# Cross-attention loop schedule: placing the shared misc PSUM bank's users and the max-score chunks over the twelve steps of an iteration

A Trainium2 kernel in raw Bass, reviewed for correctness before it was run.

## The reference

~~~python
import numpy as np
import jax
import jax.numpy as jnp
def _softmax(x, axis=-1):
    return jax.nn.softmax(x, axis=axis)
def _gelu(x):
    return jax.nn.gelu(x, approximate=True)
def _silu(x):
    return jax.nn.silu(x)
def _sigmoid(x):
    return jax.nn.sigmoid(x)
def _layernorm(x, axis=-1, eps=1e-05):
    m = jnp.mean(x, axis=axis, keepdims=True)
    v = jnp.var(x, axis=axis, keepdims=True)
    return (x - m) / jnp.sqrt(v + eps)
def _scatter_add(tgt, idx, src, axis=0):
    return tgt.at[idx].add(src)
def _segment_sum(src, seg, n):
    return jax.ops.segment_sum(src, seg, n)
kernel_name = 'mk_decoder_postln_d1_seqx_r8_0e14db'
def setup_inputs(seed: int=0):
    np.random.seed(seed)
    _w = jnp.asarray
    def _rec_inputs():
        import jax
        import jax.numpy as jnp
        _rk = jax.random.key(seed)
        x = 7.22e-05 + 1 * jax.random.normal(jax.random.fold_in(_rk, 1), (32, 56, 128), jnp.float32)
        _lenS = 56 - jax.random.randint(jax.random.fold_in(_rk, 7), (32,), 0, max(1, 56 // 4) + 1, jnp.int32)
        _lenS2 = 1500 - jax.random.randint(jax.random.fold_in(_rk, 8), (32,), 0, max(1, 1500 // 4) + 1, jnp.int32)
        _ctx_1024P = jax.random.normal(jax.random.fold_in(_rk, 11), (32, 16, 128), jnp.float32)
        _ctx_1024c = jax.random.dirichlet(jax.random.fold_in(_rk, 511), 0.3 * jnp.ones((16,), jnp.float32), (32, 1500))
        _ctx_1024t = jnp.einsum('bsk,bkd->bsd', _ctx_1024c, _ctx_1024P)
        _ctx_1024t = _ctx_1024t * jax.lax.rsqrt(jnp.mean(jnp.square(_ctx_1024t)) + 1e-12) * 0.953939
        ctx_1024 = 4.13588e-05 + 0.999923 * (_ctx_1024t + 0.3 * jax.random.normal(jax.random.fold_in(_rk, 611), (32, 1500, 128), jnp.float32))
        return (x, ctx_1024)
    x, ctx_1024 = _rec_inputs()
    def _L0_attn_setup():
        import jax, jax.numpy as jnp
        import numpy as np
        B, T, C = (8, 256, 128)
        key = jax.random.key(seed)
        ks = jax.random.split(key, 5)
        s_in = 1.0 / np.sqrt(C)
        s3 = 1.0 / np.sqrt(3 * C)
        return {'x': jax.random.normal(ks[0], (B, T, C), dtype=jnp.float32), 'w_attn': jax.random.normal(ks[1], (C, 3 * C), dtype=jnp.float32) * s_in, 'b_attn': jnp.zeros((3 * C,), dtype=jnp.float32), 'w_proj': jax.random.normal(ks[2], (C, C), dtype=jnp.float32) * s_in, 'b_proj': jnp.zeros((C,), dtype=jnp.float32)}
    _L0_attn_all = _L0_attn_setup()
    _L0_attn_in = {k: v for k, v in _L0_attn_all.items() if k in ('w_attn', 'b_attn', 'w_proj', 'b_proj')}
    del _L0_attn_all
    def _L0_xattn_setup():
        import math
        import jax, jax.numpy as jnp
        import numpy as np
        NUM_BUCKETS = 32
        MAX_DISTANCE = 128
        NUM_HEADS = 16
        def _relative_position_bucket_bidirectional(relative_position):
            nb = NUM_BUCKETS // 2
            buckets = (relative_position > 0).astype(jnp.int32) * nb
            rp = jnp.abs(relative_position)
            max_exact = nb // 2
            is_small = rp < max_exact
            rp_safe = jnp.maximum(rp, 1)
            large = max_exact + (jnp.log(rp_safe.astype(jnp.float32) / max_exact) / math.log(MAX_DISTANCE / max_exact) * (nb - max_exact)).astype(jnp.int32)
            large = jnp.minimum(large, nb - 1)
            return buckets + jnp.where(is_small, rp, large)
        def compute_bias(rel_bias, tgt_len, src_len):
            ctx = jnp.arange(tgt_len)[:, None]
            mem = jnp.arange(src_len)[None, :]
            buckets = _relative_position_bucket_bidirectional(mem - ctx)
            values = rel_bias[buckets]
            return jnp.transpose(values, (2, 0, 1))[None]
        key = jax.random.key(seed)
        ks = jax.random.split(key, 7)
        B, S, D = (4, 256, 128)
        s = 1.0 / math.sqrt(D)
        return {'query_states': jax.random.normal(ks[0], (B, S, D), jnp.float32), 'key_value_states': jax.random.normal(ks[1], (B, S, D), jnp.float32), 'wq': jax.random.normal(ks[2], (D, D), jnp.float32) * s, 'wk': jax.random.normal(ks[3], (D, D), jnp.float32) * s, 'wv': jax.random.normal(ks[4], (D, D), jnp.float32) * s, 'wo': jax.random.normal(ks[5], (D, D), jnp.float32) * s, 'rel_bias': jax.random.normal(ks[6], (NUM_BUCKETS, NUM_HEADS), jnp.float32)}
    _L0_xattn_all = _L0_xattn_setup()
    _L0_xattn_in = {k: v for k, v in _L0_xattn_all.items() if k in ('wq', 'wk', 'wv', 'wo', 'rel_bias')}
    del _L0_xattn_all
    def _L0_ffn_setup():
        import jax, jax.numpy as jnp
        import numpy as np
        D_IN, D_HID = (128, 512)
        def _ternary(key, shape):
            return jax.random.randint(key, shape, -1, 2).astype(jnp.float32)
        def _tlin(x, w, s):
            return jnp.einsum('bsi,oi->bso', x, w) * s
        key = jax.random.key(seed)
        ks = jax.random.split(key, 12)
        inv = lambda fan: 1.0 / np.sqrt(fan).astype(np.float32)
        return {'x': jax.random.normal(ks[0], (4, 256, D_IN), dtype=jnp.float32), 'w1_w': _ternary(ks[1], (D_HID, D_IN)), 'w1_s': jax.random.uniform(ks[2], (D_HID,), dtype=jnp.float32) * inv(D_IN), 'w2_w': _ternary(ks[3], (D_HID, D_IN)), 'w2_s': jax.random.uniform(ks[4], (D_HID,), dtype=jnp.float32) * inv(D_IN), 'h1_w': _ternary(ks[5], (D_HID, D_HID)), 'h1_s': jax.random.uniform(ks[6], (D_HID,), dtype=jnp.float32) * inv(D_HID), 'h2_w': _ternary(ks[7], (D_HID, D_HID)), 'h2_s': jax.random.uniform(ks[8], (D_HID,), dtype=jnp.float32) * inv(D_HID), 'w3_w': _ternary(ks[9], (D_IN, D_HID)), 'w3_s': jax.random.uniform(ks[10], (D_IN,), dtype=jnp.float32) * inv(D_HID)}
    _L0_ffn_all = _L0_ffn_setup()
    _L0_ffn_in = {k: v for k, v in _L0_ffn_all.items() if k in ('w1_w', 'w1_s', 'w2_w', 'w2_s', 'h1_w', 'h1_s', 'h2_w', 'h2_s', 'w3_w', 'w3_s')}
    del _L0_ffn_all
    return {'x': x, 'ctx_1024': ctx_1024, 'L0_attn_w_attn': _L0_attn_in['w_attn'], 'L0_attn_b_attn': _L0_attn_in['b_attn'], 'L0_attn_w_proj': _L0_attn_in['w_proj'], 'L0_attn_b_proj': _L0_attn_in['b_proj'], 'L0_xattn_wq': _L0_xattn_in['wq'], 'L0_xattn_wk': _L0_xattn_in['wk'], 'L0_xattn_wv': _L0_xattn_in['wv'], 'L0_xattn_wo': _L0_xattn_in['wo'], 'L0_xattn_rel_bias': _L0_xattn_in['rel_bias'], 'L0_ffn_w1_w': _L0_ffn_in['w1_w'], 'L0_ffn_w1_s': _L0_ffn_in['w1_s'], 'L0_ffn_w2_w': _L0_ffn_in['w2_w'], 'L0_ffn_w2_s': _L0_ffn_in['w2_s'], 'L0_ffn_h1_w': _L0_ffn_in['h1_w'], 'L0_ffn_h1_s': _L0_ffn_in['h1_s'], 'L0_ffn_h2_w': _L0_ffn_in['h2_w'], 'L0_ffn_h2_s': _L0_ffn_in['h2_s'], 'L0_ffn_w3_w': _L0_ffn_in['w3_w'], 'L0_ffn_w3_s': _L0_ffn_in['w3_s']}
def reference(x, ctx_1024, L0_attn_w_attn, L0_attn_b_attn, L0_attn_w_proj, L0_attn_b_proj, L0_xattn_wq, L0_xattn_wk, L0_xattn_wv, L0_xattn_wo, L0_xattn_rel_bias, L0_ffn_w1_w, L0_ffn_w1_s, L0_ffn_w2_w, L0_ffn_w2_s, L0_ffn_h1_w, L0_ffn_h1_s, L0_ffn_h2_w, L0_ffn_h2_s, L0_ffn_w3_w, L0_ffn_w3_s):
    import jax
    import jax.numpy as jnp
    def _L0_attn_ref(x, w_attn, b_attn, w_proj, b_proj):
        import jax, jax.numpy as jnp
        import numpy as np
        B, T, C = (8, 256, 128)
        Bv, Tv, Cv = x.shape
        qkv = x @ w_attn + b_attn
        q, k, v = jnp.split(qkv, 3, axis=-1)
        mask = jnp.where(jnp.tril(jnp.ones((Tv, Tv), dtype=jnp.bool_)), 0.0, -10000000000.0)
        attn = jnp.einsum('btc,bsc->bts', q, k) / jnp.sqrt(jnp.float32(Cv)) + mask
        attn = jax.nn.softmax(attn, axis=-1)
        out = jnp.einsum('bts,bsc->btc', attn, v)
        return out @ w_proj + b_proj
    def _L0_xattn_ref(query_states, key_value_states, wq, wk, wv, wo, rel_bias):
        import math
        import jax, jax.numpy as jnp
        import numpy as np
        NUM_BUCKETS = 32
        MAX_DISTANCE = 128
        NUM_HEADS = 16
        def _relative_position_bucket_bidirectional(relative_position):
            nb = NUM_BUCKETS // 2
            buckets = (relative_position > 0).astype(jnp.int32) * nb
            rp = jnp.abs(relative_position)
            max_exact = nb // 2
            is_small = rp < max_exact
            rp_safe = jnp.maximum(rp, 1)
            large = max_exact + (jnp.log(rp_safe.astype(jnp.float32) / max_exact) / math.log(MAX_DISTANCE / max_exact) * (nb - max_exact)).astype(jnp.int32)
            large = jnp.minimum(large, nb - 1)
            return buckets + jnp.where(is_small, rp, large)
        def compute_bias(rel_bias, tgt_len, src_len):
            ctx = jnp.arange(tgt_len)[:, None]
            mem = jnp.arange(src_len)[None, :]
            buckets = _relative_position_bucket_bidirectional(mem - ctx)
            values = rel_bias[buckets]
            return jnp.transpose(values, (2, 0, 1))[None]
        B, T, D = query_states.shape
        S = key_value_states.shape[1]
        H = NUM_HEADS
        dh = D // H
        def shape(x, L):
            return jnp.transpose(x.reshape(B, L, H, dh), (0, 2, 1, 3))
        q = shape(query_states @ wq, T)
        k = shape(key_value_states @ wk, S)
        v = shape(key_value_states @ wv, S)
        bias = compute_bias(rel_bias, T, S)
        scores = jnp.einsum('bhtd,bhsd->bhts', q, k) + bias
        weights = jax.nn.softmax(scores, axis=-1)
        attn = jnp.einsum('bhts,bhsd->bhtd', weights, v)
        attn = jnp.transpose(attn, (0, 2, 1, 3)).reshape(B, T, D)
        return attn @ wo
    def _L0_ffn_ref(x, w1_w, w1_s, w2_w, w2_s, h1_w, h1_s, h2_w, h2_s, w3_w, w3_s):
        import jax, jax.numpy as jnp
        import numpy as np
        D_IN, D_HID = (128, 512)
        def _ternary(key, shape):
            return jax.random.randint(key, shape, -1, 2).astype(jnp.float32)
        def _tlin(x, w, s):
            return jnp.einsum('bsi,oi->bso', x, w) * s
        h = jax.nn.silu(_tlin(x, w1_w, w1_s)) * _tlin(x, w2_w, w2_s)
        h = jax.nn.gelu(_tlin(h, h1_w, h1_s), approximate=False)
        h = jax.nn.gelu(_tlin(h, h2_w, h2_s), approximate=False)
        return _tlin(h, w3_w, w3_s)
    x = _layernorm(x + _L0_attn_ref(x, L0_attn_w_attn, L0_attn_b_attn, L0_attn_w_proj, L0_attn_b_proj), axis=-1)
    x = _layernorm(x + _L0_xattn_ref(x, ctx_1024, L0_xattn_wq, L0_xattn_wk, L0_xattn_wv, L0_xattn_wo, L0_xattn_rel_bias), axis=-1)
    x = _layernorm(x + _L0_ffn_ref(x, L0_ffn_w1_w, L0_ffn_w1_s, L0_ffn_w2_w, L0_ffn_w2_s, L0_ffn_h1_w, L0_ffn_h1_s, L0_ffn_h2_w, L0_ffn_h2_s, L0_ffn_w3_w, L0_ffn_w3_s), axis=-1)
    return x
_drawn_inputs = setup_inputs
def setup_inputs(seed=0):
    import zlib
    import numpy as np
    out = dict(_drawn_inputs(seed))
    spreads = {'L0_attn_b_attn': (0.0, 0.1), 'L0_attn_b_proj': (0.0, 0.1)}
    factors = {'L0_ffn_w1_w': 8.0,
     'L0_ffn_w1_s': 8.0,
     'L0_ffn_w2_w': 8.0,
     'L0_ffn_w2_s': 8.0,
     'L0_ffn_h1_w': 8.0,
     'L0_ffn_h1_s': 8.0,
     'L0_ffn_h2_w': 8.0,
     'L0_ffn_h2_s': 8.0,
     'L0_ffn_w3_w': 8.0,
     'L0_ffn_w3_s': 8.0}
    for name, (base, spread) in spreads.items():
        noise = np.random.default_rng([zlib.crc32(name.encode()), seed]).standard_normal(out[name].shape)
        drawn = base * np.exp(spread * noise) if base else spread * noise
        out[name] = jnp.asarray(drawn.astype(out[name].dtype))
    for name, factor in factors.items():
        out[name] = (out[name] * factor).astype(out[name].dtype)
    return out
~~~

## The kernel before

This version passed the check below.

Parts that the change does not touch are left out, as marked.

~~~python
from contextlib import ExitStack
import numpy as np
import concourse.bass as bass
from concourse import mybir
F32 = mybir.dt.float32
BF16 = mybir.dt.bfloat16
ALU = mybir.AluOpType
ACT = mybir.ActivationFunctionType
AX = mybir.AxisListType
B, T, C, S = 32, 56, 128, 1500
H, DH = 16, 8
HID = 512
P = 128
EPS = 1e-5
TOK = B * T
GB = 8
NG = B // GB
GT = GB * T
TT = 2 * T
NTG = GT // TT
PAIRS = H // 2
SLOTS = 6
KPART = (0, 1, 2, 0, 1, 0)
QPART = (0, 0, 0, 1, 1, 2)
STEP = SLOTS + 1
LANES = 2 * DH
M_ROW = STEP * LANES - 1
AUG = M_ROW + 3
HT = H * T
HALF = HT // 2
ST = -(-S // P)
CH = 500
NCH = S // CH
BOUND = (0, S - 2 * 512, S - 512, S)
FIRST_CH = BOUND[1]
RING = 3
SA_K = 2
SPARE = 2
Q_LOAD = 16 * SLOTS
BODY = 6
HEAD_START = 8
NEAR = 146
URANGE = NEAR + T - 1
VG = 6
A_COLS, B_COLS = 3 * T, 2 * T
PIECES = 5
E_RING = 4
ST_BANKS, MAX_BANKS = 3, 3
MASKED = -10000000000.0
LOWEST = -3.0e38
TWO_ONES = float(np.array([0x3F803F80], np.uint32).view(np.float32)[0])
def st_rows(j):
    return min(P, S - j * P)
class Shared:
    pass
def stack_rows(slot, first=0, lanes=LANES):
    return slice(STEP * first + slot, STEP * (first + lanes - 1) + slot + 1, STEP)
def stack_k(sp, d, m, u, signal, part=None):
    r = u % RING
# ... lines 60 to 86 left out
def self_attention_block(nc, d, m):
    with ExitStack() as ctx:
        sem = lambda n: ctx.enter_context(nc.semaphore("sa_" + n))
        sb = lambda n, sh, dt=F32: ctx.enter_context(nc.sbuf_tensor(n, sh, dt))
# ... lines 91 to 110 left out
        ps = ctx.enter_context(nc.psum_tensor("sa_ps", [P, 8, 512], F32))
# ... lines 112 to 122 left out
        K_AT, K_BANK = {1: 0, 5: 1}, (6, 2)
        NEAR_AT = {7: 0, 8: 1}
# ... lines 125 to 131 left out
        NIN, NLD = 16 * 4, 16 * 5
# ... lines 133 to 205 left out
        def _(pe):
            pe.wait_ge(s_ur, 32)
            nc.tensor.matmul(ps[0:H, 5, 0:URANGE], rel[:, :], onehot[:, :], start=True, stop=True).then_inc(s_u, 1)
            for g, st in schedule((5, 1, 3, 4, 0, 2, 6)):
# ... lines 210 to 261 left out
                if st == 2:
                    pe.wait_ge(s_p, g + 1)
                    if g:
                        pe.wait_ge(s_pte, g)
                    else:
                        pe.wait_ge(s_ue, 1)
                    for b in range(GB):
                        mm = nc.tensor.transpose(ps[0:T, 5, b * T:(b + 1) * T], sc[:, g, b, :], m.ident[0:T, 0:T])
                    mm.then_inc(s_pt, 1)
                if st == 3:
                    pe.wait_ge(s_pte, g + 1)
                    pe.wait_ge(s_ve, g + 1)
                    if g:
                        pe.wait_ge(s_oe, g)
                    else:
                        pe.wait_ge(s_kf, 3)
                    for b in range(GB):
# ... lines 279 to 420 left out
def feed_forward(nc, d, m, ctx, ps, ca):
    KC = HID // P
    sem = lambda n: ctx.enter_context(nc.semaphore("ff_" + n))
    sb = lambda n, sh, dt=F32: ctx.enter_context(nc.sbuf_tensor(n, sh, dt))
# ... lines 425 to 430 left out
    LAST = RING * PAIRS * S // 2
# ... lines 432 to 445 left out
    NLD = 16 * 10
    f = Shared()
    BANKS = 6
# ... lines 449 to 452 left out
    Y_BANK, T_BANK = (0, 1, 2, 1), 0
# ... lines 454 to 480 left out
    def constants(pool):
        nc.gpsimd.memset(eps[:, :], EPS).then_inc(s_eps, 1)
    def project(pe, g):
        if g == 0:
            pe.wait_ge(m.s_wo, 16)
            pe.wait_ge(m.s_mr, B * PAIRS * NCH)
        if g == 3:
            pe.wait_ge(s_ye, 2)
        pe.wait_ge(ca.s_xh, 2 * GB * (g + 1))
        for i in range(NTG):
            t0 = g * GT + i * TT
            for k in range(2):
                mm = nc.tensor.matmul(ps[0:TT, Y_BANK[g], i * C:(i + 1) * C], m.xh[:, k, t0:t0 + TT],
                                      m.wo[:, k, :], start=(k == 0), stop=(k == 1))
        mm.then_inc(s_y, 1)
    def tensor(pe):
        def transposes(g):
            pe.wait_ge(s_x2, g + 1)
            if g:
                pe.wait_ge(s_te, g)
            for i in range(NTG):
                mm = nc.tensor.transpose(ps[:, T_BANK, i * TT:(i + 1) * TT], x2[:, g, i, :], m.ident[0:TT, 0:TT])
            mm.then_inc(s_t, 1)
        def product(n):
            kind, g, o, w = items[n]
            free(pe, n)
            if kind == "in":
                pe.wait_ge(s_te, g + 1)
                mm = nc.tensor.matmul(ps[:, bank(n), 0:GT], (w1, w2)[w][:, o * P:(o + 1) * P], x2t[:, g, :],
                                      start=True, stop=True)
            else:
                weights, src, s = (h1, ha, s_u) if kind == "h1" else (h2, hb, s_h1)
                pe.wait_ge(s, (g + 1) * KC)
                for k in range(KC):
                    mm = nc.tensor.matmul(ps[:, bank(n), 0:GT], weights[:, k, o * P:(o + 1) * P], src[:, k, g, :],
                                          start=(k == 0), stop=(k == KC - 1))
            mm.then_inc(s_mm, 1)
        def output(g):
            pe.wait_ge(s_h2, (g + 1) * KC)
            if g >= 2:
                pe.wait_ge(s_y3e, g - 1)
            for i in range(NTG):
                for k in range(KC):
                    mm = nc.tensor.matmul(ps[0:TT, g % 2, i * C:(i + 1) * C], ha[:, k, g, i * TT:(i + 1) * TT],
                                          w3[:, k, :], start=(k == 0), stop=(k == KC - 1))
            mm.then_inc(s_y3, 1)
        transposes(0)
        pe.wait_ge(s_ld, NLD)
        for g in range(NG):
            for n in range(2 * KC * g, 2 * KC * (g + 1)):
                product(n)
                if n == 2 * KC * g + KC and g + 1 < NG:
                    transposes(g + 1)
            if g == 0:
                project(pe, 3)
        for n in range(2 * KC * NG, 3 * KC * NG):
            product(n)
        for g in range(NG):
            for n in range(KC * (3 * NG + g), KC * (3 * NG + g + 1)):
                product(n)
            if g:
                output(g - 1)
        output(NG - 1)
    def deviation(act, g, last=0):
        if (g, last) == (0, 0):
            act.wait_ge(s_eps, 1)
        act.wait_ge(s_var, last + g + 1)
        nc.scalar.activation(sd[:, g, :], mv[:, g, :, 1], ACT.Sqrt, bias=eps[:, 0:1]).then_inc(s_sd, 1)
    def scalar(act):
        def transposed(g):
            act.wait_ge(s_t, g + 1)
            nc.scalar.copy(x2t[:, g, :], ps[:, T_BANK, 0:GT]).then_inc(s_te, 1)
        transposed(0)
        act.wait_ge(s_ld, NLD)
        for g in range(NG):
            for o in range(KC):
                n = number["in", g, o, 0]
                act.wait_ge(s_mm, n + 1)
                if g * KC + o >= 2:
                    act.wait_ge(s_u, g * KC + o - 1)
                nc.scalar.activation(gate[:, o % 2, :], ps[:, bank(n), 0:GT], ACT.Silu,
                                     scale=scales[:, 0, o:o + 1]).then_inc(s_g, 1)
                if o == KC // 2 and g + 1 < NG:
                    transposed(g + 1)
            if g + 2 < NG:
                deviation(act, g + 2)
        for kind, row, dst, s in (("h1", 2, hb, s_h1), ("h2", 3, ha, s_h2)):
            for g in range(NG):
                for o in range(KC):
                    n = number[kind, g, o, 0]
                    act.wait_ge(s_mm, n + 1)
                    nc.scalar.activation(dst[:, o, g, :], ps[:, bank(n), 0:GT], ACT.Gelu,
                                         scale=scales[:, row, o:o + 1]).then_inc(s, 1)
                if kind == "h2" and g:
                    deviation(act, g - 1, NG)
        deviation(act, NG - 1, NG)
    count = [0]
    def link(dve, ins):
        count[0] += 1
        ins.then_inc(s_ch, 1)
        dve.wait_ge(s_ch, count[0])
    def residual(dve, g):
        dve.wait_ge(s_y, g + 1)
        nc.vector.tensor_tensor(res[:, g, :, :].rearrange("p i c -> p (i c)"), ps[0:TT, Y_BANK[g], :],
                                res[:, g, :, :].rearrange("p i c -> p (i c)"), ALU.add).then_inc(s_ye, 1)
        dve.wait_ge(s_ye, g + 1)
    def moments(dve, g):
        for i in range(NTG):
            ins = nc.vector.bn_stats(stats[:, g, i, :], res[:, g, i, :])
        link(dve, ins)
        for i in range(NTG):
            ins = nc.vector.bn_aggr(mv[:, g, i, :], stats[:, g, i, :])
        ins.then_inc(s_var, 1)
    def scaled(dve, g, dst, done, last=0):
        dve.wait_ge(s_sd, last + g + 1)
        link(dve, nc.vector.reciprocal(rstd[:, g, :], sd[:, g, :]))
        for i in range(NTG):
            ins = nc.vector.tensor_scalar(dst[:, g, i, :], res[:, g, i, :], mv[:, g, i, 0:1],
                                          rstd[:, g, i:i + 1], ALU.subtract, ALU.mult)
        ins.then_inc(done, 1)
    def vector(dve):
        dve.wait_ge(s_ld, NLD)
        for g in range(NG):
            for o in range(KC):
                n = number["in", g, o, 1]
                dve.wait_ge(s_mm, n + 1)
                dve.wait_ge(s_g, g * KC + o + 1)
                nc.vector.scalar_tensor_tensor(out=ha[:, o, g, :], in0=ps[:, bank(n), 0:GT],
                                               scalar=scales[:, 1, o:o + 1], in1=gate[:, o % 2, :],
                                               op0=ALU.mult, op1=ALU.mult).then_inc(s_u, 1)
            if g == 1:
                residual(dve, 3)
            if g + 2 < NG:
                moments(dve, g + 2)
                scaled(dve, g + 2, x2, s_x2)
        for g in range(NG):
            dve.wait_ge(s_y3, g + 1)
            nc.vector.tensor_tensor(y3[:, g % 2, :, :], ps[0:TT, g % 2, :].rearrange("p (i c) -> p i c", i=NTG),
                                    s3[:, :].unsqueeze(1).broadcast_to([TT, NTG, C]), ALU.mult).then_inc(s_y3e, 1)
            dve.wait_ge(s_y3e, g + 1)
            link(dve, nc.vector.tensor_tensor(res[:, g, :, :], y3[:, g % 2, :, :], x2[:, g, :, :], ALU.add))
            moments(dve, g)
            scaled(dve, g, res, s_o, NG)
    f.loads, f.stores, f.constants, f.project, f.tensor = loads, stores, constants, project, tensor
    f.deviation, f.scalar, f.residual, f.moments, f.vector = deviation, scalar, residual, moments, vector
    f.scaled = lambda dve, g: scaled(dve, g, x2, s_x2)
    return f
def cross_attention_and_feed_forward_block(nc, d, m):
    with ExitStack() as ctx:
        sem = lambda n: ctx.enter_context(nc.semaphore("ca_" + n))
        sb = lambda n, sh, dt=F32: ctx.enter_context(nc.sbuf_tensor(n, sh, dt))
        wk, wv, sel, ctxt = m.wk, m.wv, m.sel, m.ctxt
        k_left, kpart = sb("k_left", [C, S]), sb("kpart", [C, 3, S], BF16)
        e_sb = sb("e_sb", [P, E_RING, HT])
        nm3, nmp, ident_b = sb("nm3", [TT, 3, PAIRS], BF16), sb("nmp", [3 * PAIRS, TT], BF16), sb("ident_b", [TT, TT], BF16)
        x_sb, den, rec = sb("x_sb", [P, PIECES * T]), sb("den", [P, PIECES * T]), sb("rec", [P, PIECES * T])
        own, x_own = sb("own", [P, PIECES]), sb("x_own", [P, PIECES * T])
        ps = ctx.enter_context(nc.psum_tensor("ps", [P, 8, 512], F32))
        max_ps, st_ps, pv_ps, misc = ps[:, 0:3, :], ps[:, 3:6, :], ps[:, 6, :], ps[:, 7, :]
        nm_ps = pv_ps[:, 512 - 2 * PAIRS:512].rearrange("q (i p) -> q i p", i=2)
        s_own = sem("own")
        s_ctx = m.s_ctx
        s_kw, s_q = [sem(f"kw{i}") for i in range(3)], [sem(f"q{r}") for r in range(RING)]
        s_md = [sem(f"md{r}") for r in range(2)]
        s_mx, s_mr = m.s_mx, m.s_mr
        s_st, s_kp, s_vp, s_nt, s_pv, s_dn = (sem(n) for n in ("st", "kp", "vp", "nt", "pv", "dn"))
        s_kf, s_ve, s_ex, s_xr, s_nr, s_dr = (sem(n) for n in ("kf", "ve", "ex", "xr", "nr", "dr"))
        s_kr, s_k3, s_ro, s_n0, s_n1, s_n2, s_ib = (sem(n) for n in ("kr", "k3", "ro", "n0", "n1", "n2", "ib"))
        s_nb, s_nm, s_rc, s_xo, s_xh, s_kz = (sem(n) for n in ("nb", "nm", "rc", "xo", "xh", "kz"))
        ca = Shared()
        ca.s_xr, ca.s_dr, ca.s_xh, ca.kpart = s_xr, s_dr, s_xh, kpart
        f = feed_forward(nc, d, m, ctx, ps, ca)
        block = ctx.enter_context(nc.Block())
        def batch(g, u):
            return BODY * g + u
        def run(iteration):
            def whole(eng):
                for b in range(FIRST, B + 1):
                    iteration(0, b)
            return whole
        def filled(g, n, ring, step):
            return BODY // ring * step * g + step * (n // ring + 1)
        def later(g, n):
            return SA_K <= n < B
        def wait(eng, s, v):
            if not isinstance(v, int) or v > 0:
                eng.wait_ge(s, v)
        def live(g, n):
            return not isinstance(g, int) or 0 <= n < B
        FIRST = -2
        M0 = ST - HEAD_START // 2
        CHUNKS = PAIRS * NCH
        PROJECT = {(B - 1, 2): 0, (B - 1, 4): 1, (B, 1): 2}
        PAIRED = ST // 2
        NMT = M0 + 1
        MISC = {8: ("v", 0, 2), NMT: ("nmt", 0, 1), 10: ("v", 1, 2), 0: ("k", 0, 3), 1: ("v", 2, 1),
                3: ("k", 1, 3), 5: ("k", 2, 3), 7: ("den", 0, -1)}
        LATE, AT_ONCE = (1, 3, 5), (0, 2)
        NM, REC_A, REC_B, XH = M0 - 1, 8, 9, 11
        def max_items(g, u, j):
            for i in range(2):
                lag, n = (1, 2 * (j + ST - M0) + i) if j < M0 else (2, 2 * (j - M0) + i)
                if live(g, u + lag):
                    yield lag, n, n // PAIRS, n % PAIRS
        def max_order(g, u, j):
            items = list(max_items(g, u, j))
            if j == ST - 1:
                return items[:1]
            if j == 0:
                return [(lag - 1, n, c, p) for lag, n, c, p in list(max_items(g, u - 1, ST - 1))[1:]] + items
            return items
        def reduce_order(g, u, j):
            if j == 0:
                return max_order(g, u, 0)[:-1]
            return (max_order(g, u, 0)[-1:] if j == 1 else []) + max_order(g, u, j)
        def misc_user(g, u, j):
            user = MISC.get(j)
            if (u, j) == (FIRST + 1, 0):
                user = None
            if (u, j) == (FIRST + 1, 2):
                user = ("k", 0, 3)
            return user if user and (later if user[0] == "k" else live)(g, u + user[2]) else None
        def misc_free(pe, g, u, j):
            for back in range(1, 4 * ST):
                uu, jj = u + (j - back) // ST, (j - back) % ST
                user = misc_user(g, uu, jj)
                if user:
                    kind, part, lag = user
                    n = batch(g, uu + lag)
                    if kind == "k":
                        pe.wait_ge(s_kf, 3 * (n - SA_K) + part + 1)
                    elif kind == "v":
                        pe.wait_ge(s_ve, 3 * n + part + 1)
                    else:
                        pe.wait_ge(s_dr if kind == "den" else s_nr, n + 1)
                    return
        @block.tensor
        def _(pe):
            def scores(g, u, j):
                if j == 0:
                    pe.wait_ge(s_md[u % 2], filled(g, u, 2, 16))
                K = st_rows(j)
                for h in range(2):
                    w = 2 * (batch(g, u) * ST + j) + h
                    wait(pe, s_ex, w - ST_BANKS + 1)
                    for p in range(4):
                        mm = nc.tensor.matmul(st_ps[0:K, w % ST_BANKS, p * TT:(p + 1) * TT],
                                              m.kst[0:AUG, u % RING, 4 * h + p, j * P:j * P + K],
                                              m.qst[0:AUG, u % RING, 4 * h + p, :],
                                              start=True, stop=True)
                    mm.then_inc(s_st, 1)
            def max_chunk(g, u, item):
                lag, n, c, p = item
                r = (u + lag) % RING
                if n == 0:
                    if later(g, u + lag):
                        pe.wait_ge(s_q[r], filled(g, u + lag - SA_K, RING, Q_LOAD))
                    else:
                        pe.wait_ge(m.s_ql[r], Q_LOAD)
                    pe.wait_ge(m.s_kl[r], filled(g, u + lag, RING, 96))
                wait(pe, s_mr, batch(g, u + lag) * CHUNKS + n - MAX_BANKS + 1)
                max_scores(nc, m, max_ps[:, n % MAX_BANKS, :], r, c, p).then_inc(s_mx, 1)
            def value_pair(g, u, t):
                n = batch(g, u)
                wait(pe, s_ex, 2 * (n * ST + t + 2))
                if t == 0:
                    wait(pe, s_xr, n)
                    wait(pe, s_ve, 3 * n + 3)
                for j in (t, t + 1):
                    K = st_rows(j)
                    for q in range(4):
                        nc.tensor.matmul(pv_ps[32 * q:32 * q + 32, 0:A_COLS],
                                         m.vals[0:K, u % 2, j, 32 * q:32 * q + 32],
                                         e_sb[0:K, j % E_RING, q * A_COLS:(q + 1) * A_COLS],
                                         start=(j == 0), stop=(j == ST - 1), skip_group_check=True)
                for j in (t, t + 1):
                    K = st_rows(j)
                    for i in range(2):
                        q = i + 2 * (j % 2)
                        off = 4 * A_COLS + i * B_COLS
                        mm = nc.tensor.matmul(pv_ps[32 * q:32 * q + 32, A_COLS:A_COLS + B_COLS],
                                              m.vals[0:K, u % 2, j, 32 * (4 + i):32 * (5 + i)],
                                              e_sb[0:K, j % E_RING, off:off + B_COLS],
                                              start=False, stop=(j >= ST - 2), skip_group_check=True)
                mm.then_inc(s_pv, 1)
            def iteration(g, u):
                for j in range(ST):
                    if live(g, u):
                        scores(g, u, j)
                    chunks = max_order(g, u, j)
                    if chunks:
                        max_chunk(g, u, chunks[0])
                    if j == NMT and live(g, u + 1):
                        pe.wait_ge(s_nm, batch(g, u + 1) + 1)
                    pv = (g, u - 1, ST - 2) if j == 1 else (g, u, j - 3)
                    if j % 2 and live(g, pv[1]):
                        value_pair(*pv)
                    user = misc_user(g, u, j)
                    if user and user[0] == "nmt":
                        misc_free(pe, g, u, j)
                        pe.wait_ge(s_ib, 1)
                        nc.tensor.matmul(misc[0:3 * PAIRS, 0:TT], nm3[:, :, :].rearrange("q i p -> q (i p)"),
                                         ident_b[:, :], start=True, stop=True).then_inc(s_nt, 1)
                    for item in chunks[1:]:
                        max_chunk(g, u, item)
                    if (u, j) in PROJECT:
                        f.project(pe, PROJECT[u, j])
                    if not user or user[0] == "nmt":
                        continue
                    kind, part, lag = user
                    if u < 0:
                        pe.wait_ge(m.s_w, 16 * 3)
                    misc_free(pe, g, u, j)
                    n, r = batch(g, u + lag), (u + lag) % RING
                    if kind in ("k", "v") and part == 0:
                        pe.wait_ge(s_ctx[r], filled(g, u + lag, RING, 16))
                    if kind == "k":
                        nc.tensor.matmul(misc[:, 0:CH], wk[:, :], ctxt[:, r, part * CH:(part + 1) * CH],
                                         start=True, stop=True).then_inc(s_kp, 1)
                    if kind == "v":
                        for i in range(4):
                            t = 4 * part + i
                            mm = nc.tensor.matmul(misc[0:st_rows(t), i * C:(i + 1) * C],
                                                  ctxt[:, r, t * P:t * P + st_rows(t)], wv[:, :],
                                                  start=True, stop=True)
                        mm.then_inc(s_vp, 1)
                    if kind == "den":
                        pe.wait_ge(s_xr, n + 1)
                        nc.tensor.matmul(misc[:, 0:A_COLS], sel[:, 0, :], x_sb[:, 0:A_COLS], start=True, stop=True)
                        nc.tensor.matmul(misc[:, A_COLS:A_COLS + B_COLS], sel[:, 1, :],
                                         x_sb[:, A_COLS:A_COLS + B_COLS], start=True, stop=True).then_inc(s_dn, 1)
            run(iteration)(pe)
            f.tensor(pe)
        @block.vector
        def _(dve):
            def iteration(g, u):
                b = batch(g, u)
                for j in range(ST):
                    if j < 2 and live(g, u):
                        for h in range(2):
                            w = 2 * (b * ST + j) + h
                            dve.wait_ge(s_st, w + 1)
                            if j == 0:
                                t, near = st_ps[:, w % ST_BANKS, 0:HALF], m.near_t0[:, h * HALF:(h + 1) * HALF]
                            else:
                                t = st_ps[0:NEAR - P, w % ST_BANKS, 0:HALF].rearrange("p (h t) -> p h t", t=T)
                                t = t[:, :, T - NEAR + P:T]
                                near = m.near_t1[:, h * HALF:(h + 1) * HALF].rearrange("p (h t) -> p h t", t=T)
                                near = near[:, :, T - NEAR + P:T]
                            nc.vector.tensor_tensor(t, t, near, ALU.add).then_inc(s_nb, 1)
                    if (u, j) == (B - 1, 6):
                        for grp in range(2):
                            f.residual(dve, grp)
                            f.moments(dve, grp)
                    if (u, j) == (B, 0):
                        f.scaled(dve, 0)
                        f.scaled(dve, 1)
                        f.residual(dve, 2)
                    if j == XH and live(g, u - 1):
                        dve.wait_ge(s_ro, b)
                        dve.wait_ge(s_rc, 2 * b)
                        nc.vector.tensor_tensor(rec[:, :], x_own[:, :], rec[:, :], ALU.mult).then_inc(s_xo, 1)
                    for lag, n, c, p in reduce_order(g, u, j):
                        dve.wait_ge(s_mx, (b + lag) * CHUNKS + n + 1)
                        reduce_scores(nc, m, max_ps[:, n % MAX_BANKS, :], (u + lag) % 2, c, p).then_inc(s_mr, 1)
                    if j == NM and live(g, u + 1):
                        dve.wait_ge(s_mr, (b + 2) * CHUNKS)
                        wait(dve, s_nt, b + 1)
                        wait(dve, s_nm, b + 1)
                        nc.vector.tensor_reduce(nm_ps[0:TT, 0, :], m.cmax[:, (u + 1) % 2, :, :].rearrange("q c p -> q p c"),
                                                AX.X, ALU.max, negate=True).then_inc(s_n0, 1)
                        dve.wait_ge(s_n0, b + 2)
                        nc.vector.tensor_copy(nm3[:, 0, :], nm_ps[0:TT, 0, :]).then_inc(s_n1, 1)
                        dve.wait_ge(s_n1, 2 * b + 3)
                        nc.vector.tensor_tensor(nm_ps[0:TT, 1, :], nm_ps[0:TT, 0, :], nm3[:, 0, :], ALU.subtract).then_inc(s_n1, 1)
                        dve.wait_ge(s_n1, 2 * b + 4)
                        nc.vector.tensor_copy(nm3[:, 1, :], nm_ps[0:TT, 1, :]).then_inc(s_n2, 1)
                        dve.wait_ge(s_n2, b + 2)
                        nc.vector.tensor_tensor(nm3[:, 2, :], nm_ps[0:TT, 1, :], nm3[:, 1, :], ALU.subtract).then_inc(s_nm, 1)
                    if live(g, u - 1):
                        if j == REC_A:
                            dve.wait_ge(s_dr, b)
                            wait(dve, s_xh, 2 * (b - 1))
                            nc.vector.reciprocal(rec[:, 0:A_COLS], den[:, 0:A_COLS]).then_inc(s_rc, 1)
                        if j == REC_B:
                            nc.vector.reciprocal(rec[:, A_COLS:A_COLS + B_COLS],
                                                 den[:, A_COLS:A_COLS + B_COLS]).then_inc(s_rc, 1)
                        if j == XH:
                            dve.wait_ge(s_xo, b)
                            for i, (lo, hi) in enumerate(((0, A_COLS), (A_COLS, A_COLS + B_COLS))):
                                nc.vector.tensor_reduce(m.xh[:, i, bass.ds((b - 1) * T, T)],
                                                        rec[:, lo:hi].rearrange("p (i t) -> p t i", t=T),
                                                        AX.X, ALU.add).then_inc(s_xh, 1)
            run(iteration)(dve)
            f.vector(dve)
        @block.scalar
        def _(act):
            def v_copy(n, u, c):
                act.wait_ge(s_vp, 3 * n + c + 1)
                src = misc[:, :].rearrange("p (i n) -> p i n", i=4)
                dst = m.vals[:, u % 2, 4 * c:4 * c + 4, :]
                nc.scalar.copy(dst[:, :, 0:128].rearrange("p i (g n) -> p i g n", g=4)[:, :, :, 0:24],
                               src[:, :, 0:96].rearrange("p i (g n) -> p i g n", g=4))
                nc.scalar.copy(dst[:, :, 128:192].rearrange("p i (g n) -> p i g n", g=2)[:, :, :, 0:16],
                               src[:, :, 96:128].rearrange("p i (g n) -> p i g n", g=2)).then_inc(s_ve, 1)
            def first_of_k(g, u, j):
                kind, part, lag = misc_user(g, u, j)
                n = batch(g, u + lag)
                act.wait_ge(s_kp, 3 * (n - SA_K) + part + 1)
                if n > SA_K:
                    act.wait_ge(s_k3, 3 * (n - SA_K - 1) + part + 1)
                if part == 0:
                    wait(act, s_kw[0], 16 * (n - SA_K))
                nc.scalar.copy(kpart[:, 0, part * CH:(part + 1) * CH], misc[:, 0:CH])
            def rest_of_k(part):
                cols = slice(part * CH, (part + 1) * CH)
                nc.scalar.copy(k_left[:, cols], misc[:, 0:CH]).then_inc(s_kf, 1)
            def late_copies(g, u, j):
                u, j = (u, j) if j >= 0 else (u - 1, j + ST)
                user = misc_user(g, u, j)
                if user and user[0] == "v" and j in LATE:
                    v_copy(batch(g, u + user[2]), u + user[2], user[1])
                if user and user[0] == "k" and j not in AT_ONCE:
                    if j in LATE:
                        first_of_k(g, u, j)
                    rest_of_k(user[1])
            def iteration(g, u):
                b = batch(g, u)
                for j in range(ST):
                    if live(g, u):
                        K = st_rows(j)
                        wait(act, s_pv, b * PAIRED + j // 2 - 1)
                        for h in range(2):
                            w = 2 * (b * ST + j) + h
                            if j < 2:
                                act.wait_ge(s_nb, 4 * b + 2 * j + h + 1)
# ... lines 917 to 919 left out
                            if h == 0:
                                late_copies(g, u, j - 1)
                    else:
                        late_copies(g, u, j - 1)
                    if (u, j) == (B, 0):
# ... lines 925 to 931 left out
                    if user:
                        kind, part, lag = user
                        n = batch(g, u + lag)
                        if kind == "k" and j not in LATE:
                            first_of_k(g, u, j)
                            if j in AT_ONCE:
                                rest_of_k(part)
                        if kind == "v" and j not in LATE:
                            v_copy(n, u + lag, part)
                        if kind == "nmt":
                            act.wait_ge(s_nt, n + 1)
                            if live(g, u):
                                act.wait_ge(s_md[u % 2], filled(g, u, 2, 16))
                            nc.scalar.copy(nmp[:, :], misc[0:3 * PAIRS, 0:TT]).then_inc(s_nr, 1)
                        if kind == "den":
                            act.wait_ge(s_dn, n + 1)
                            wait(act, s_rc, 2 * n)
                            nc.scalar.copy(den[:, :], misc[:, 0:PIECES * T]).then_inc(s_dr, 1)
            run(iteration)(act)
            f.scalar(act)
# ... lines 952 to 987 left out
        def _(sp):
# ... lines 989 to 996 left out
            def iteration(g, u):
                b = batch(g, u)
                if u == FIRST + 1:
                    send_rows(g, u)
                if later(g, u + 2):
                    wait(sp, s_st, 2 * b * ST)
                    if u + 2 == SPARE:
                        sp.wait_ge(s_kz, 32)
# ... lines 1005 to 1009 left out
                if u == B - 1:
                    sp.wait_ge(s_vp, 3 * B)
                    sp.wait_ge(s_st, 2 * (B - 2) * ST)
                    f.loads(sp)
                if live(g, u + 4) and u > FIRST:
                    if live(g, u + 1):
                        sp.wait_ge(s_vp, 3 * (b + 2))
                    load_ctx(b + 4, u + 4)
                if later(g, u + 3):
                    sp.wait_ge(s_kf, 3 * (u + 4 - SA_K))
                    store_k(u + 3, 0)
                if live(g, u + 1) and u > FIRST + 1:
                    send_rows(g, u)
                if later(g, u + 3):
# ... lines 1024 to 1026 left out
                    store_k(u + 3, 2)
            load_ctx(FIRST + 4, FIRST + 4)
            sp.dma_start(m.wo[:, :, :], d["wo"]).then_inc(m.s_wo, 16)
            sp.dma_start(own[:, :], d["own"]).then_inc(s_own, 16)
# ... lines 1031 to 1038 left out
def build(nc, d):
    with ExitStack() as ctx:
        sb = lambda n, sh, dt=F32: ctx.enter_context(nc.sbuf_tensor(n, sh, dt))
# ... lines 1042 to 1046 left out
        m.s_qd = [ctx.enter_context(nc.semaphore(f"qd{g}")) for g in range(NG)]
        m.s_ql = [ctx.enter_context(nc.semaphore(f"ql{n}")) for n in range(SA_K)]
        m.s_kl = [ctx.enter_context(nc.semaphore(f"kl{r}")) for r in range(RING)]
        m.s_ctx = [ctx.enter_context(nc.semaphore(f"ctx{r}")) for r in range(RING)]
        m.s_w = ctx.enter_context(nc.semaphore("w"))
        m.s_mx, m.s_mr = ctx.enter_context(nc.semaphore("mx")), ctx.enter_context(nc.semaphore("mr"))
        m.s_wo = ctx.enter_context(nc.semaphore("wo_ready"))
# ... lines 1054 to 1057 left out
        with ExitStack() as inner:
            ib = lambda n, sh, dt=F32: inner.enter_context(nc.sbuf_tensor(n, sh, dt))
# ... lines 1060 to 1064 left out
            m.near_out, m.cmax = ib("near_out", [TT, MAX_BANKS, FIRST_CH], BF16), ib("cmax", [TT, 2, NCH, PAIRS])
            m.vals = ib("vals", [P, 2, ST, 32 * VG])
            self_attention_block(nc, d, m)
            cross_attention_and_feed_forward_block(nc, d, m)
def _bucket_start():
    return [1, 2, 3, 4, 5, 6, 7, 8, 12, 16, 23, 32, 46, 64, 91]
def _onehot():
    starts = _bucket_start()
    out = np.zeros((32, URANGE), np.float32)
    for u in range(URANGE):
        r = u - (T - 1)
        out[(16 if r > 0 else 0) + sum(abs(r) >= x for x in starts), u] += 1.0
        out[31, u] -= 1.0
    return out
# ... lines 1079 to 1096 left out
def _own():
    out = np.zeros((P, PIECES), np.float32)
    for row in range(P):
        for i in range(PIECES):
            out[row, i] = row % 32 // 8 == (i if i < 3 else i - 3)
    return out
def kernel(x, ctx_1024, L0_attn_w_attn, L0_attn_b_attn, L0_attn_w_proj, L0_attn_b_proj, L0_xattn_wq, L0_xattn_wk,
# ... lines 1104 to 1126 left out
    for name, a in arrays.items():
        a = np.ascontiguousarray(a)
        ins[f"in_{name}"] = a
        d[name] = nc.dram_tensor(f"in_{name}", a.shape, mybir.dt.from_np(a.dtype), kind="ExternalInput").ap()
    d["out"] = nc.dram_tensor("out", (TOK, C), F32, kind="ExternalOutput").ap()
    d["skew"] = nc.dram_tensor("skew", (H, T, URANGE), F32, kind="Internal").ap()
    d["qslots"] = nc.dram_tensor("qslots", (2, SLOTS, C // 2, TOK), BF16, kind="Internal").ap()
    d["kparts"] = nc.dram_tensor("kparts", (RING, 2, 3, C // 2, S), BF16, kind="Internal").ap()
# ... lines 1135 to 1138 left out
~~~

## The change

The change re-spaces the work that the tensor engine does between the score tiles of the cross-attention loop. Some users of the shared `misc` bank (K parts 1 and 2, V part 2, the denominator) move to other steps. The 24 max-score chunks of a batch follow a per-step table `MANY`, instead of two per step, so that steps with little other work take more of them. The denominator and the first reciprocal come earlier, and the late-copy lists on the scalar engine are adjusted to match.

~~~diff
--- before.py
+++ after.py
@@ -672,15 +672,17 @@
         CHUNKS = PAIRS * NCH
         PROJECT = {(B - 1, 2): 0, (B - 1, 4): 1, (B, 1): 2}
         PAIRED = ST // 2
         NMT = M0 + 1
-        MISC = {8: ("v", 0, 2), NMT: ("nmt", 0, 1), 10: ("v", 1, 2), 0: ("k", 0, 3), 1: ("v", 2, 1),
-                3: ("k", 1, 3), 5: ("k", 2, 3), 7: ("den", 0, -1)}
-        LATE, AT_ONCE = (1, 3, 5), (0, 2)
-        NM, REC_A, REC_B, XH = M0 - 1, 8, 9, 11
+        MISC = {0: ("k", 0, 3), 2: ("k", 1, 3), 3: ("den", 0, -1), 4: ("v", 2, 1), 6: ("k", 2, 3),
+                8: ("v", 0, 2), NMT: ("nmt", 0, 1), 10: ("v", 1, 2)}
+        LATE, AT_ONCE = (), (3, 6)
+        MANY = {8: 3, 9: 1, 10: 3, 11: 1, 0: 2, 1: 1, 2: 3, 3: 3, 4: 2, 5: 1, 6: 3, 7: 1}
+        NM, REC_A, REC_B, XH = M0 - 1, 4, 8, 11
         def max_items(g, u, j):
-            for i in range(2):
-                lag, n = (1, 2 * (j + ST - M0) + i) if j < M0 else (2, 2 * (j - M0) + i)
+            lag = 1 if j < M0 else 2
+            first = sum(MANY[(M0 + i) % ST] for i in range((j - M0) % ST))
+            for n in range(first, first + MANY[j]):
                 if live(g, u + lag):
                     yield lag, n, n // PAIRS, n % PAIRS
         def max_order(g, u, j):
             items = list(max_items(g, u, j))
@@ -696,9 +698,9 @@
         def misc_user(g, u, j):
             user = MISC.get(j)
             if (u, j) == (FIRST + 1, 0):
                 user = None
-            if (u, j) == (FIRST + 1, 2):
+            if (u, j) == (FIRST + 1, 3):
                 user = ("k", 0, 3)
             return user if user and (later if user[0] == "k" else live)(g, u + user[2]) else None
         def misc_free(pe, g, u, j):
             for back in range(1, 4 * ST):
~~~

## The check

The check is the build for the chip, then a run in the instruction-level simulator with its race detector on. The run must end, and the outputs must be finite and agree with the reference within bounds. The ways it can end:

A. it passes
B. a data race: two accesses to the same memory (SBUF, PSUM or DRAM) that nothing orders, a PSUM bank conflict among them
C. a semaphore race: a wait that different increments can meet, or an increment or clear that is not ordered with a wait and can change what the wait sees
D. deadlock or hang: instructions wait on each other for ever, whether the build finds the cycle, the simulator stops, or the run times out
E. NaN or inf turns up in an output or on the way
F. wrong values: finite, but they differ from the reference by more than the check allows
G. a read of memory that was never written or still holds another tile's data, or an access out of bounds
H. the build refuses the kernel: no space, an operand or instruction that the hardware rules do not allow, or a check of the builder such as low-precision accumulation
I. the chip stops the program with an error

## The review, before the run

**Max chunks.** `MANY` sums to 8 over steps 8–11 and to 16 over steps 0–7, which makes 24 = `CHUNKS`. `first` gives 0, 3, 4, 7 at steps 8–11, then 8, 10, 11, 14, 17, 19, 20, 23. Chunk 23 falls at step 7, where `NM` waits for `(b + 2) * CHUNKS`. Step 11 now has one item, so `items[:1]` takes it and nothing carries to step 0. `reduce_order` still takes one of step 0's two items at step 0 and the other at step 1. Chunk order is unchanged, so `n % MAX_BANKS` and the `s_mr` waits hold. A three-chunk step needs only chunks reduced in earlier steps. Safe.

**Values.** `v2` at step 4 writes `vals` slot `(u+1) % 2`, last read by batch u-1. The scalar engine has by then waited for `s_pv >= 6b + 1`, which covers all of that batch. `v0` and `v1` are where they were. Safe.

**Denominator.** At step 3 PE needs `s_xr >= b`, which `value_pair` at t = 0 already asked for in that step. The copy to `den` waits `s_rc >= 2n`, and REC_A at step 4 waits `s_dr >= b`. `rec` is guarded by `s_xh` and `s_rc`. Safe.

**K parts in steady state.** Order is 0, 1, 2 at steps 0, 2, 6. Parts 0 and 1 finish through `late_copies` one step later. Part 2 finishes at once (`AT_ONCE` has 6). `s_kp` and `s_kf` count in part order. Safe.

**K parts in the first trip that has them, u = FIRST + 1 = -1 (batch 2).** This place deserves the least trust. Step 0 is set to None and `if (u, j) == (FIRST + 1, 3)` yields `("k", 0, 3)`. Step 2 is no longer overridden, so `MISC[2] = ("k", 1, 3)` applies, and `later(g, 2)` is true. The order there is part 1 at step 2, part 0 at step 3, part 2 at step 6. The old table had part 0 at 2 and part 1 at 3.

Two things follow:

- PE waits for the context only under `part == 0`. At step 2 it waits for `s_w` and for `s_ve >= 2` (from `v1` of batch 0 at u = -2), then multiplies from `ctxt[:, 2, 500:1000]`. That slot is filled by `load_ctx(FIRST + 4, FIRST + 4)`, issued by SP at the start of this block. Nothing PE has waited for implies `s_ctx[2] >= 16`: the earlier V products waited on `s_ctx[0]`, and `s_w` counts weight loads. The matmul read and the DMA write of slot 2 are unordered. The skill page "DMA: Bandwidth & Descriptors" says that only the full completion increment shows that the data has landed.
- The counts then lock. That product raises `s_kp` to 1. The scalar engine's `first_of_k` at step 2 waits for `3*0 + 1 + 1 = 2`. PE's part 0 at step 3 calls `misc_free`, finds part 1 as the previous user and waits for `s_kf >= 2`. `s_kf` is still 0, because `rest_of_k` for part 1 comes after the blocked `first_of_k`. PE waits for ACT and ACT waits for PE.

Both faults come from the same reordering. The unordered read executes at step 2, before either engine is stuck, so a detector that works by ordering should report it first. If it sees only accesses that overlap in time, or reports at the end, the lock shows instead. If the load were late enough, the product would read what the slot held before the load.

**Shapes, dtypes, numerics.** No operand, slice or dtype changes; the diff touches only the schedule tables.

Chances: A 0.02, B 0.52, C 0.01, D 0.39, E 0.01, F 0.01, G 0.03, H 0.01, I 0.00.

Forecast: B

## The result

The version failed with a data race.

~~~text
RaceCondition: Single-core race (core 0)
READ(ctxt) without proper synchronization with prior op WRITE(ctxt) that updates ctx2 to 16, but this READ only waited on ctx2 >= 0. The prior op is SDMA packets on HWDGE queue of SP (qSPDynamicHW) engines 0,1,2,3,4,5,6,7,8,9,10,11,12,13,14,15 (#64 on engine 0).
Prior Instruction I-16692 :  SP DMACopy out=[dt.float32@ctxt_set+3000:[[4500, 128], [1, 1500]]] in=[dt.float32@in_ctxT_set+384000:[[1500, 128], [1, 1500]]] queue=qSPDynamicHW mode=Copy oob_is_err=True cce_op=AluOpType.bypass single_packet=False ant_dge_precooked=True  update:S[ctx2]+=16
Current Instruction I-760 :  PE Matmult wait:S[ca_ve]>=2 out=[dt.float32@ps_set+3584:[[4096, 128], [1, 500]]] in=[dt.float32@ctxt_set+3500:[[4500, 128], [1, 500]], dt.float32@wk_set:[[128, 128], [1, 128]]] start_tensor_calc=True stop_tensor_calc=True tile_size=(128, 128) tile_position=(0, 0)  update:S[ca_kp]++1
~~~

## The repair

A later version passed the same check. Against the failing version:

~~~diff
--- before.py
+++ after.py
@@ -667,23 +667,23 @@
                 eng.wait_ge(s, v)
         def live(g, n):
             return not isinstance(g, int) or 0 <= n < B
         FIRST = -2
         M0 = ST - HEAD_START // 2
         CHUNKS = PAIRS * NCH
         PROJECT = {(B - 1, 2): 0, (B - 1, 4): 1, (B, 1): 2}
         PAIRED = ST // 2
         NMT = M0 + 1
-        MISC = {0: ("k", 0, 3), 2: ("k", 1, 3), 3: ("den", 0, -1), 4: ("v", 2, 1), 6: ("k", 2, 3),
-                8: ("v", 0, 2), NMT: ("nmt", 0, 1), 10: ("v", 1, 2)}
-        LATE, AT_ONCE = (), (3, 6)
-        MANY = {8: 3, 9: 1, 10: 3, 11: 1, 0: 2, 1: 1, 2: 3, 3: 3, 4: 2, 5: 1, 6: 3, 7: 1}
-        NM, REC_A, REC_B, XH = M0 - 1, 4, 8, 11
+        MISC = {0: ("k", 0, 3), 2: ("v", 2, 1), 5: ("k", 1, 3), 7: ("den", 0, -1), 8: ("k", 2, 3),
+                NMT: ("nmt", 0, 1), 10: ("v", 0, 2), 11: ("v", 1, 2)}
+        LATE, AT_ONCE = (5, 10), (0, 3, 8)
+        MANY = {8: 1, 9: 1, 10: 2, 11: 2, 0: 2, 1: 1, 2: 2, 3: 1, 4: 2, 5: 4, 6: 2, 7: 4}
+        NM, REC_A, REC_B, XH = M0 - 1, 8, 9, 11
         def max_items(g, u, j):
             lag = 1 if j < M0 else 2
             first = sum(MANY[(M0 + i) % ST] for i in range((j - M0) % ST))
             for n in range(first, first + MANY[j]):
                 if live(g, u + lag):
                     yield lag, n, n // PAIRS, n % PAIRS
         def max_order(g, u, j):
             items = list(max_items(g, u, j))
             if j == ST - 1:
~~~

## Why

**The fault.** For the K products, PE waits for the context load only when the first part is issued:

`if kind in ("k", "v") and part == 0:`
`pe.wait_ge(s_ctx[r], filled(g, u + lag, RING, 16))`

Parts 1 and 2 have no wait of their own for the load. They are safe only because PE issues part 0 of the same batch earlier.

The change breaks that order in one trip. `later(g, u + 3)` is first true at u = -1, for batch 2. In that trip `misc_user` sets step 0 to `None` and replaces one other step by `("k", 0, 3)`.

- Before: the override was at step 2 and part 1 at step 3 (`3: ("k", 1, 3)`). Part 0 came first.
- After: the override is at step 3 (`if (u, j) == (FIRST + 1, 3):`) and part 1 is at step 2 (`2: ("k", 1, 3)`). Part 1 comes first.

**How the message comes about.** Slot r = 2 % 3 = 2. The load writes at `ctxt_set+3000`, which is slot 2 (2 × 1500), from `in_ctxT_set+384000`, which is batch 2 (2 × 128 × 1500). The read is at `ctxt_set+3500`, 500 columns into that slot, so it is part 1. Its `wait:S[ca_ve]>=2` is what `misc_free` gives at (-1, 2): the previous user is V part 1 of batch 0 at step 10 of u = -2, so 3·0 + 1 + 1 = 2.

PE's V products up to then were batch 0's, which waited on `s_ctx[0]`. Hence `this READ only waited on ctx2 >= 0`, where `filled(0, 2, 3, 16)` = 16 was needed.

**A lock behind it, not run.** In code order:

1. PE at step 2 issues part 1, and `s_kp` becomes 1.
2. ACT at step 2 enters `first_of_k` and waits for `s_kp >= 2`. The signal on `s_kf` that follows part 1 comes after this wait.
3. PE at step 3 calls `misc_free` before part 0 and waits for `s_kf >= 2`.

PE waits for ACT's copies and ACT waits for PE's next product. The checker stopped at the race, so this is counted from the lines and not observed.

**The repair.** The line that cures the fault is `MISC`, which moves part 1 to `5: ("k", 1, 3)` and part 2 to step 8. The override at step 3 is unchanged. At u = -1 the order is now 0, 1, 2 at steps 3, 5, 8. Part 0 waits for `s_ctx[2] >= 16` and PE's program order covers the other two. `s_kp` and `s_kf` again count in part order, so the lock goes too. This restores the ordering rather than silencing the check, although the rule "part 0 first" remains implicit.

`LATE` and `AT_ONCE` set when ACT empties the bank and add no context wait. `REC_A` and `REC_B` follow the denominator to step 7. `MANY` redistributes the max chunks. The V moves and these lines have nothing to do with the message.

**Not settled.** No run shows a version with only the K order corrected. Whether the failing table's `MANY`, V and denominator placement would pass alone is therefore open.

## On a chip

It would do harm on a chip. PE could multiply from a slot whose load has not landed, since the Trainium skill page "DMA: Bandwidth & Descriptors" says only the full increment of 16 means that all data has arrived. By the counts in the code PE and ACT would then lock at the next K part, so a hang is the likelier visible result; neither was run on a chip.

## The review in hindsight

The review was right, and its forecast was B. The deciding step was to expand the first trip separately instead of trusting the steady-state order: "The order there is part 1 at step 2, part 0 at step 3, part 2 at step 6." It then asked which wait covers part 1 and found "PE waits for the context only under `part == 0`".

Its details match the tool's message: slot 2, columns 500 to 1000, and `s_ve >= 2`, the wait printed on the instruction. The review also named `s_w`, which the message does not print.

It also worked out from the counts the lock that would follow, which was not observed, and gave D 0.39. It chose B because the unordered read comes at step 2, before either engine is stuck, and the checker did report that first.

## What to carry to other kernels

When a wait is issued only by the first piece of a group, any change to a schedule table must keep that piece first on that engine in every trip. Expand the trips that have overrides (warm-up and tail) as well as the steady state, because an override and a table entry can swap places there. Semaphores that count pieces in order depend on the same order, so recount them against the expanded list.
